# A change to a kernel

A Trainium2 kernel in raw Bass. Each change is traced through the code before it is run; then its result is given, and at the end why.

## The inputs

From the reference program:

~~~python
kernel_name = 'mk_adaln_ffn_d1_seqx_r8_1971d6'
~~~

The reference program's inputs, by name, type and shape:

~~~text
x: float32 [32, 128, 128]
fside_BxS_0: float32 [32, 128]
itok_BxSxS_0_4: int32 [32, 128, 128]
fside_BxSxS_0: float32 [32, 128, 128]
cond_2048: float32 [32, 256]
mask_BxS_ff1: float32 [32, 128]
mask_BxS_ff0: float32 [32, 128]
L0_cond_init_mem: float32 [1, 128]
L0_cond_w_qin: float32 [128, 128]
L0_cond_b_qin: float32 [128]
L0_cond_w_pl: float32 [128, 128]
L0_cond_b_pl: float32 [128]
L0_cond_w_pc: float32 [128, 128]
L0_cond_b_pc: float32 [128]
L0_cond_w_q: float32 [128, 384]
L0_cond_b_q: float32 [128]
L0_cond_w_k: float32 [128, 384]
L0_cond_b_k: float32 [128]
L0_cond_w_v: float32 [128, 384]
L0_cond_b_v: float32 [128]
L0_cond_w_pk: float32 [128, 128]
L0_cond_b_pk: float32 [128]
L0_cond_w_pv: float32 [128, 128]
L0_cond_b_pv: float32 [128]
L0_cond_w_mu: float32 [128, 256]
L0_cond_b_mu: float32 [128]
L0_cond_w_cb: float32 [128, 256]
L0_cond_b_cb: float32 [128]
L0_ffn_in_proj_w: float32 [384, 128]
L0_ffn_in_proj_b: float32 [384]
L0_ffn_out_proj_w: float32 [128, 128]
L0_ffn_out_proj_b: float32 [128]
L0_ffn_ln1_g: float32 [128]
L0_ffn_ln1_b: float32 [128]
L0_ffn_ln2_g: float32 [128]
L0_ffn_ln2_b: float32 [128]
L0_ffn_w_group: float32 [128, 4]
L0_ffn_b_group: float32 [4]
L0_ffn_w_expert: float32 [4, 128, 2]
L0_ffn_b_expert: float32 [4, 2]
L0_ffn_w1: float32 [8, 128, 256]
L0_ffn_b1: float32 [8, 256]
L0_ffn_w2: float32 [8, 256, 128]
L0_ffn_b2: float32 [8, 128]
~~~

## The kernel

This version passes the check below. Parts that the changes do not touch are left out, as marked.

~~~python
from contextlib import ExitStack
import numpy as np
import concourse.bass as bass
from concourse import mybir
F32 = mybir.dt.float32
BF16 = mybir.dt.bfloat16
I32 = mybir.dt.int32
ALU = mybir.AluOpType
ACT = mybir.ActivationFunctionType
AX_X = mybir.AxisListType.X
B, N, D = 32, 128, 128
TOK = B * N
GB = 4
G = B // GB
GT = GB * N
T_ITER = 4
TYPES = 4
ALPHA = 0.2
BIG = float(2.0 ** 53)
NPART = 3
QK = 2 * TYPES
GROUPS_E, EXPERTS, FF = 4, 8, 256
LOGITS = GROUPS_E + EXPERTS
WCOLS = {}
def _columns():
    at = 0
# ... lines 27 to 40 left out
HEADS = 16
HD = D // HEADS
VW = HD + 1
STRIP = 32
# ... lines 45 to 50 stand in the diff
SLOTS = TILES
COUNTED = 6
FIRST = -((EXPERTS * (N - 1) - COUNTED * GT) // N)
# ... lines 54 to 58 left out
EPS = 1e-5
# ... lines 60 to 67 stand in the diff
    return at
NC = _constants()
WORK = 17024
def shape_constants():
    c = np.zeros((128, NC), np.float32)
# ... lines 73 to 89 stand in the diff
    at["iota"][:] = np.arange(EXPERTS) - EXPERTS
    at["base"][:] = np.arange(EXPERTS) * REGION
    at["half"][:] = -0.5
    at["before"][:] = np.triu(np.ones((128, 128)), 1)
# ... lines 94 to 99 left out
def build(nc, x, xT, adj, mask, weights, rowvecs, consts, ids, w1, w2, b2, out):
    sorted_rows = nc.dram_tensor("sorted_rows", (DUMMY + N, ROW), F32, kind="Internal").ap()
    with ExitStack() as ctx:
        def sb(name, shape, dt=F32):
            return ctx.enter_context(nc.sbuf_tensor(name, shape, dt))
        def sem(name):
            return ctx.enter_context(nc.semaphore(name))
        x_t = sb("x_t", [128, TOK])
        ctx_t = sb("ctx_t", [128, TOK])
# ... lines 109 to 111 left out
        ident_h = sb("ident_h", [128, 128], BF16)
# ... lines 113 to 143 left out
        w_v = A(128, 2, GB, 2, D + QK)
        ck_w2 = A(128, T_ITER * B, TYPES)
        bk_w2 = A(128, T_ITER * B * TYPES)
# ... lines 147 to 149 left out
        w_x = A(128, B, D + TYPES + T_ITER * TYPES)
# ... lines 151 to 153 left out
        logit = A(128, GB, N)
        leaky = A(128, GB, N)
        expo = A(128, GB, N)
        prob = A(128, GB, N)
# ... lines 158 to 165 stand in the diff
        elu_e = sb("elu_e", [128, B])
        elu_s = sb("elu_s", [128, B])
        cmd = sb("cmd", [128, T_ITER, B])
        ck = sb("ck", [128, T_ITER * B])
        cv = sb("cv", [128, T_ITER, B])
        bq_w1 = sb("bq_w1", [128, TYPES])
        query_fold = sb("query_fold", [128, 3, TYPES])
# ... lines 173 to 180 stand in the diff
        inv = sb("inv", [128, GB])
        xc_s = Bf(128, 4, GT)
        v_a = Bf(128, 2, GB, VROW)
        nmp = Bf(128, 2, PER_R, N, dt=BF16)
# ... lines 185 to 239 left out
        turn = sb("turn", [128, EXPERTS])
# ... lines 241 to 270 left out
        def W(name, c=0, n=D):
            a = WCOLS[name][0] + c * D
            return w[:, a:a + n]
        def bias(name):
            a = WCOLS["bias"][0] + BIAS[name]
            return w[:, a:a + 1]
        def C(name):
            a, b = CCOLS[name]
            return cst[:, a:b]
# ... lines 280 to 282 left out
        def bank(name, shape, dt=F32):
            return ctx.enter_context(nc.psum_tensor(name, shape, dt))
# ... lines 285 to 296 stand in the diff
        ON = SC[:, 3, 0:N]
        Y0, Y1 = ST[:, 0, :], ST[:, 1, :]
        HB = ST[:, 2, 0:D + LOGITS]
        XT = [SC[:, 2, 0:D], SC[:, 1, 0:D]]
        HT = [ST[:, 0, 0:FF], SC[:, 0, 0:FF]]
        YB = [ST[:, 3, 0:D], SC[:, 3, 0:D]]
# ... lines 303 to 307 left out
        (z_chain, cmd_mm, cmd_ready, ck_mm, cv_mm, ck_ready,
         cv_ready, ckw2_ready, bkw2_ready, bqw1_ready, fold_mm, fold_ready, qfold_mm, kbias_mm,
         kbias_ready, qbias_mm, qbias_ready, consts_ready, wx_ready, wv_const) = (sem(n) for n in (
             "z_chain", "cmd_mm", "cmd_ready",
             "ck_mm", "cv_mm", "ck_ready", "cv_ready", "ckw2_ready", "bkw2_ready", "bqw1_ready", "fold_mm",
             "fold_ready", "qfold_mm", "kbias_mm", "kbias_ready", "qbias_mm", "qbias_ready",
             "consts_ready", "wx_ready", "wv_const"))
# ... lines 315 to 324 stand in the diff
        def S(name):
            if name not in sems:
                sems[name] = sem(name)
            return sems[name]
        STEPS = T_ITER * G
# ... lines 330 to 340 left out
        LAST = 6
# ... lines 342 to 351 stand in the diff
            eng.wait_ge(vx_mm, pair + 1)
            bs = slice(2 * pair, 2 * pair + 2)
            vb = V[:, 2 * (pair % 2):2 * (pair % 2) + 2, :]
            copy(vx[:, bs, :], vb[:, :, 0:D])
            copy(qkx[:, bs, :, 0:TYPES], vb[:, :, D:D + TYPES].unsqueeze(2).broadcast_to([128, 2, T_ITER, TYPES]))
            copy(qkx[:, bs, :, TYPES:QK], vb[:, :, D + TYPES:D + TYPES * (1 + T_ITER)]
                 .rearrange("p b (t i) -> p b t i", i=TYPES)).then_inc(read, 1)
        block = ctx.enter_context(nc.Block())
        @block.sync
        def _(sp):
# ... lines 362 to 365 left out
            sp.dma_start(x_t[:, :], xT).then_inc(in_x, 16)
# ... lines 367 to 413 left out
            for r in range(4):
# ... lines 415 to 420 stand in the diff
            pool.tensor_copy(w_x[:, :, D:D + TYPES],
                             query_fold[:, 0, :].unsqueeze(1).broadcast_to([128, B, TYPES])).then_inc(wx_ready, 1)
            for t in range(T_ITER):
# ... lines 424 to 429 left out
            def key_columns(t, g):
                pool.tensor_copy(w_v[:, g % 2, :, :, D + TYPES:D + QK],
                                 key_fold[:, 1:3, bass.ds(t, 1), g * GB:(g + 1) * GB, :]
                                 .rearrange("p c t b i -> p (t b) c i")).then_inc(wv_ready, 1)
# ... lines 434 to 436 left out
            for g in range(G):
                pool.wait_ge(vx_act, g + 1)
                pool.wait_ge(vx_dve, g + 1)
# ... lines 440 to 459 stand in the diff
            pool.memset(nmp[:, :, :, :], 0.0).then_inc(S("va_zero"), 1)
            pool.wait_ge(S("va_zero"), 1)
            for par in range(2):
                ones = v_a[:, par, :, 0:HEADS * VW].rearrange("p b (h c) -> p b h c", c=VW)[:, :, :, HD]
                pool.memset(ones, 1.0).then_inc(S("va_ones"), 1)
# ... lines 465 to 468 left out
                pool.tensor_tensor(rstd[:, :], ve[:, :], C("half"), ALU.pow).then_inc(S("rstd_ready"), 1)
            def rows_x1(p):
                pool.wait_ge(S("xn_ready"), p + 1)
                bc = lambda n: R(n).unsqueeze(1).broadcast_to([128, GB, D])
                row = rows[:, p % 2, :, :]
# ... lines 474 to 572 left out
        def _(pe):
            flat = "p a n -> p (a n)"
            pe.wait_ge(in_w, 16)
            pe.matmul(U[:, 0:B], W("qin"), w[:, WCOLS["fside"][0]:WCOLS["fside"][1]], start=True, stop=True)\
# ... lines 577 to 592 stand in the diff
                mm = pe.matmul(U[:, TYPES * c:TYPES * (c + 1)], W("wq", c),
                               w[:, WCOLS["w1t"][0]:WCOLS["w1t"][1]], start=True, stop=True)
            mm.then_inc(qfold_mm, 1)
# ... lines 596 to 604 stand in the diff
                if g >= 2:
                    pe.wait_ge(pl_done, g - 1)
                pe.matmul(TB[g % 2][:, :, :].rearrange(flat), W("pl"), x_t[:, g * GT:(g + 1) * GT],
                          start=True, stop=True).then_inc(pl_mm, 1)
            pe.wait_ge(wx_ready, 1 + T_ITER)
            pe.wait_ge(wv_const, 4)
            for b in range(B):
                if b % 2 == 0 and b >= GB:
                    pe.wait_ge(vx_act if b % GB == 0 else vx_dve, b // GB)
                mm = pe.matmul(V[:, b % GB, 0:D + TYPES * (1 + T_ITER)], x_t[:, b * N:(b + 1) * N], w_x[:, b, :],
# ... lines 615 to 737 stand in the diff
                    .then_inc(S("cond_mm"), 1)
            def query(g, out):
                pe.wait_ge(S("cond_ready"), g + 1)
                pe.matmul(out, W("wi", 0), xc_s[:, g % 4, :], start=True, stop=True).then_inc(S("query_mm"), 1)
            def key(g, out):
                pe.wait_ge(S("cond_ready"), g + 1)
                pe.matmul(out, W("wi", 1), xc_s[:, g % 4, :], start=True, stop=True).then_inc(S("key_mm"), 1)
            def value(g, out):
                for b in range(GB):
                    mm = pe.matmul(out[:, b * N:(b + 1) * N], xc_s[:, g % 4, b * N:(b + 1) * N], W("wi", 2),
                                   start=True, stop=True)
                mm.then_inc(S("value_mm"), 1)
            def scores(v):
                g, b = divmod(v, GB)
                if b == 0:
# ... lines 753 to 760 stand in the diff
                                   k_m[at, g % 2, :, b * N:(b + 1) * N], start=True, stop=True)
                    if r % 2:
                        mm.then_inc(S("s_mm"), 1)
            def turned_scores(v):
# ... lines 765 to 773 left out
                for r in range(ROWS_R):
                    at = slice(STRIP * r, STRIP * (r + 1))
                    mm = pe.matmul(ST[:, r, :], ones_h[at, :], rhs_m[at, v % 2, :], start=False, stop=True)
                    if r % 2:
                        mm.then_inc(S("st_mm"), 1)
            def turn_tops(v):
                pe.wait_ge(S("parts_chain"), 4 * (v + 1))
                for i in range(PER_R):
                    mm = pe.transpose(MT[:, i * N:(i + 1) * N], nmp[:, v % 2, i, :], ident_h[:, :])
# ... lines 783 to 942 left out
            for k in range(SLOTS + LAST - 1):
# ... lines 944 to 961 left out
                if 0 <= t < SLOTS:
# ... lines 963 to 971 left out
                    for f in range(2):
                        mm = pe.matmul(HT[t % 2][:, f * N:(f + 1) * N], w1_r[:, t % 4, f * 128:(f + 1) * 128],
                                       xt_s[:, t % 2, :], start=True, stop=True)
                    mm.then_inc(S("ht_mm"), 1)
                if k < SLOTS:
# ... lines 977 to 984 left out
# ... lines 985 to 991 stand in the diff
# ... lines 992 to 996 left out
            dve.tensor_scalar(q_base[:, :], elu_s[:, :], -1.0, None, ALU.add).then_inc(z_chain, 1)
# ... lines 998 to 1005 left out
            dve.tensor_copy(ident_h[:, :], C("ident")).then_inc(consts_ready, 1)
# ... lines 1007 to 1020 left out
            for i in range(TYPES):
                dve.tensor_scalar(penalty[:, :, i, :], adjs, float(i + 1), -BIG, ALU.not_equal, ALU.mult)\
                    .then_inc(pen_done, 1)
# ... lines 1024 to 1032 stand in the diff
            for pair in range(1, B // 2, 2):
                vx_out(dve.tensor_copy, dve, vx_dve, pair)
            def pl_times_pc(s, g):
                dve.wait_ge(pc_done, s + 1)
                dve.scalar_tensor_tensor(plpc[:, g % 2, :], PC[:, :], bias("pc"), pl_t[:, g * GT:(g + 1) * GT],
                                         ALU.add, ALU.mult).then_inc(plpc_done, 1)
# ... lines 1039 to 1050 left out
            def score_columns(s, t, g):
                dve.wait_ge(v_done, s + 1)
                dve.tensor_tensor(qk[:, :, :], V[:, :, D:D + QK],
# ... lines 1054 to 1146 stand in the diff
                dst = v_a[:, g % 2, :, 0:HEADS * VW].rearrange("p b (h c) -> p b h c", c=VW)
                for b in range(GB):
                    op = dve.tensor_tensor(dst[:, b, :, 0:HD],
                                           src[:, b * N:(b + 1) * N].rearrange("p (h c) -> p h c", c=HD),
                                           R("iv").rearrange("p (h c) -> p h c", c=HD), ALU.add)
                op.then_inc(S("value_ready"), 1)
# ... lines 1153 to 1199 left out
                dve.scalar_tensor_tensor(C("gdir"), Y1[:, 0:LOGITS], -1.0 / D, gsum[:, 0, :], ALU.mult, ALU.add)\
# ... lines 1201 to 1204 left out
                dve.tensor_scalar(gsum[:, 0, :], C("gdir"), bias("bo"), None, ALU.mult).then_inc(S("gate_consts"), 1)
# ... lines 1206 to 1234 left out
            def route(p, links):
                bc = lambda ap, n: ap.unsqueeze(2).broadcast_to([128, GB, n])
                per_batch = lambda ap, n: ap.unsqueeze(1).broadcast_to([128, GB, n])
                for n in links:
# ... lines 1239 to 1248 left out
                        op = dve.scalar_tensor_tensor(pick[:, :, :], dg[:, :, :], 0.0, per_batch(C("pref"), 4),
                                                      ALU.is_equal, ALU.mult)
# ... lines 1251 to 1268 left out
                        op = dve.tensor_tensor(oh_h[:, :, :], per_batch(C("iota"), EXPERTS), bc(ev[:, :], EXPERTS),
                                               ALU.is_equal)
# ... lines 1271 to 1290 left out
                    elif n == 21:
                        op = dve.tensor_reduce(slot[:, :], rk2[:, :, :], AX_X, ALU.add)
                    else:
                        op = dve.tensor_copy(slot_i[:, p % 2, :], slot[:, :])
# ... lines 1295 to 1301 stand in the diff
            dve.memset(cs_h[:, :], 0.0).then_inc(S("cs_zero"), 1)
# ... lines 1303 to 1345 left out
                then(dve.tensor_tensor(pad_at[:, :], cnt[:, :], C("base"), ALU.add))
# ... lines 1347 to 1457 left out
        def _(act):
            act.wait_ge(z_chain, 3)
            act.activation(elu_e[:, :], elu_n[:, :], ACT.Exp).then_inc(z_chain, 1)
# ... lines 1461 to 1473 stand in the diff
                    .then_inc(fold_ready if c < 2 else msg_evac, 1)
            act.wait_ge(qfold_mm, 1)
            act.activation(query_fold[:, :, :].rearrange("p c i -> p (c i)"), U[:, 0:3 * TYPES], ACT.Copy)\
                .then_inc(S("u_out"), 1)
            for g in range(G):
                act.wait_ge(pl_mm, g + 1)
                act.activation(pl_t[:, g * GT:(g + 1) * GT], TB[g % 2][:, :, :].rearrange("p a n -> p (a n)"),
                               ACT.Identity, bias=bias("pl")).then_inc(pl_done, 1)
            for pair in range(0, B // 2, 2):
                vx_out(act.copy, act, vx_act, pair)
            def probabilities_out(s):
                act.wait_ge(pt_done, s + 1)
                act.activation(prob_t[:, :, :], PT[:, :, :], ACT.Copy).then_inc(pt_evac, 1)
            def message_out(s, t, g):
                act.wait_ge(msg_done, s + 1)
                for b in range(GB):
                    scale = cv[:, bass.ds(t, 1), g * GB + b:g * GB + b + 1].rearrange("p t b -> p (t b)")
                    op = act.activation(msg_s[:, b * N:(b + 1) * N], M[:, b, :], ACT.Copy, scale=scale)
                op.then_inc(msg_evac, 1)
# ... lines 1493 to 1503 stand in the diff
                    act.wait_ge(pt_done, s)
# ... lines 1505 to 1518 stand in the diff
                    act.activation(ctx_t[:, g * GT:(g + 1) * GT], U[:, :], ACT.Identity, bias=bias("mu"))\
                        .then_inc(S("u_out"), 1)
                else:
                    act.wait_ge(ctx_done, G + s)
# ... lines 1523 to 1550 stand in the diff
            def query_out(g, src):
                act.wait_ge(S("query_mm"), g + 1)
                act.activation(q_s[:, g % 2, :], src, ACT.Identity, scale=float(HD) ** -0.5, bias=iq_s[:, :])\
                    .then_inc(S("query_ready"), 1)
            def key_out(g, src):
                act.wait_ge(S("key_mm"), g + 1)
                act.activation(k_s[:, g % 2, :], src, ACT.Identity, bias=bias("ik")).then_inc(S("key_ready"), 1)
            def mask_queries(g):
                act.wait_ge(S("query_ready"), g + 1)
# ... lines 1560 to 1691 left out
    qt, bqt, wes = a["fside_BxSxS_0"], a["mask_BxS_ff0"], a["cond_2048"]
# ... lines 1693 to 1724 left out
~~~

## The check

Each version is built for the chip and then run in the instruction-level simulator with its race detector on. The run must end, and the outputs must be finite and agree with the reference within bounds. A version can fail by a data race, a semaphore race, a deadlock, NaN or inf, wrong values, a read of memory that it has not written, or a refusal by the build. The simulator fills memory that was never written with NaN and refuses most reads of bytes that still belong to an earlier tile. The race detector takes semaphore waits and drains, with what follows from them, as order. Queue order serves between TensorE's matmuls and transposes, except in the row-tile case below; on another engine it does not order a compute instruction's write after an earlier compute instruction's read, whatever the distance. It also counts as data races, when nothing orders them, two engines on one PSUM bank and 32-partition quadrant, reads included; two matmuls from different row tiles of one tiling mode into one bank and quadrant; and two Pool instructions in which different Q7 cores both read or both write the same 16 partitions, the cores being counted from each operand's start partition. A wait on an engine's compute instruction covers its earlier compute instructions. Most reads of SBUF or PSUM bytes last written under another tensor's name are refused, padding included.

## Change 1, to the kernel above

~~~diff
--- before.py
+++ after.py
@@ -45,6 +45,7 @@
 ROWS_R = D // STRIP
 PER_R = HEADS // ROWS_R
 VROW = 192
+VPITCH = 176
 REGION = TOK + N
 ROW = 260
 TILES = TOK // N + EXPERTS - 1
@@ -60,8 +61,7 @@
 CCOLS = {}
 def _constants():
     at = 0
-    for name, n in (("ident", 128), ("gdir", LOGITS), ("ones", 128), ("kmask", 4), ("qind", 4), ("isq", 4), ("isk", 4),
-                    ("hmask", PER_R), ("pref", 4), ("iota", 8), ("base", 8), ("half", 4), ("before", 128),
+    for name, n in (("ident", 128), ("gdir", LOGITS), ("ones", 128), ("hmask", PER_R), ("pref", 4), ("iota", 8), ("base", 8), ("half", 4), ("before", 128),
                     ("start", 32), ("upto", 64), ("tile", 40), ("less", NPART - 1)):
         CCOLS[name] = (at, at + n)
         at += n
@@ -73,17 +73,6 @@
     at = {n: c[:, a:b] for n, (a, b) in CCOLS.items()}
     at["ident"][:] = np.eye(128)
     at["ones"][:] = 1.0
-    for row in range(128):
-        b, r = divmod(row, 32)
-        part, j = divmod(r, QK)
-        if part >= NPART:
-            continue
-        if j < TYPES:
-            at["qind"][row, j] = 1.0
-            at["isq"][row, b] = 1.0
-        else:
-            at["kmask"][row, j - TYPES] = 1.0
-            at["isk"][row, b] = 1.0
     for p in range(128):
         at["hmask"][p, p // HD % PER_R] = 1.0
     at["pref"][:] = np.arange(GROUPS_E, 0, -1)
@@ -158,8 +147,9 @@
         prob_t = A(128, GB, N)
         msg_s = A(128, GT)
         ctx_raw = A(128, GT)
-        t_rhs = sb("t_rhs", [128, TYPES, N], BF16)
-        t_lhs = sb("t_lhs", [128, GB, N], BF16)
+        spread = sb("spread", [128, 1 + TYPES, GB, STRIP], BF16)
+        turned = sb("turned", [128, 1 + TYPES, N], BF16)
+        units = sb("units", [128, GB * NPART * TYPES], BF16)
         q_base = sb("q_base", [128, B])
         elu_z = sb("elu_z", [128, B])
         elu_n = sb("elu_n", [128, B])
@@ -173,8 +163,7 @@
         qbias = sb("qbias", [128, TYPES])
         qk = sb("qk", [128, GB, QK])
         res1 = sb("res1", [128, GB, QK])
-        parts = sb("parts", [128, GB, 32], BF16)
-        sel_s = sb("sel_s", [128, N], BF16)
+        parts = sb("parts", [128, GB, NPART, QK], BF16)
         neg_top = sb("neg_top", [128, GB])
         shift = sb("shift", [128, GB])
         total = sb("total", [128, GB])
@@ -285,12 +274,14 @@
         SC = bank("SC", [128, ROWS_R, GT])
         ST = bank("ST", [128, ROWS_R, GT])
         four = lambda ap: ap.rearrange("p (a n) -> p a n", a=4)
-        T0, T1 = four(SC[:, 0, :]), four(SC[:, 1, :])
-        V = SC[:, 2:4, :].rearrange("p r (a c) -> p (r a) c", c=256)
-        PC, PT, M, U = ST[:, 0, :], four(ST[:, 1, :]), four(ST[:, 2, :]), ST[:, 3, :]
-        TB = [T0, T1]
-        SEL = PT[:, 0, 0:N // 2].bitcast(BF16)
-        X0, X1 = SC[:, 2, :], SC[:, 3, :]
+        TB = [four(SC[:, b, :]) for b in range(GB)]
+        wide_v = ST[:, 0:2, :].rearrange("p r c -> p (r c)")
+        V = wide_v[:, 0:GB * VPITCH].rearrange("p (a c) -> p a c", c=VPITCH)
+        SEL = wide_v[:, GB * VPITCH:2 * GT].bitcast(BF16)
+        PT = M = four(ST[:, 2, :])
+        PC = U = ST[:, 3, :]
+        M0, PT0, PC0 = four(SC[:, 2, :]), four(SC[:, 3, :]), ST[:, 2, :]
+        X0, X1 = ST[:, 0, :], ST[:, 1, :]
         OT = SC[:, 0, :]
         OQ = SC[:, 1, :]
         MT = SC[:, 2, 0:GT // 2].bitcast(BF16)
@@ -315,10 +306,10 @@
         pl_mm, pl_done, vx_mm, vx_act, vx_dve, pen_done = (sem(n) for n in (
             "pl_mm", "pl_done", "vx_mm", "vx_act", "vx_dve", "pen_done"))
         (pc_done, plpc_done, wv_ready, v_done, qk_done, hi_done, res1_done, mid_done, parts_done,
-         v_evac, sel_done, sel_copied, ops_done, t_done, red_done, top_done, shift_done, leaky_done, exp_done,
+         v_evac, sel_done, sel_copied, placed, t_done, red_done, top_done, shift_done, leaky_done, exp_done,
          inv_done, prob_done, pt_done, pt_evac, msg_done, msg_evac, mu_done, ctx_done) = (sem(n) for n in (
              "pc_done", "plpc_done", "wv_ready", "v_done", "qk_done", "hi_done", "res1_done", "mid_done",
-             "parts_done", "v_evac", "sel_done", "sel_copied", "ops_done", "t_done", "red_done",
+             "parts_done", "v_evac", "sel_done", "sel_copied", "placed", "t_done", "red_done",
              "top_done", "shift_done", "leaky_done", "exp_done", "inv_done", "prob_done", "pt_done",
              "pt_evac", "msg_done", "msg_evac", "mu_done", "ctx_done"))
         sems = {}
@@ -342,10 +333,11 @@
         def rounds(eng, step):
             with eng.Fori(0, T_ITER - 1) as t:
                 for g in range(G):
-                    step(t, g, True, True)
+                    step(t, g)
             for g in range(G):
-                s = (T_ITER - 1) * G + g
-                step(T_ITER - 1, g, s + 1 < STEPS, s + 2 < STEPS)
+                step(T_ITER - 1, g)
+        def ahead(t, g, k):
+            return not isinstance(t, int) or t * G + g + k < STEPS
         def after(t, g, k):
             return t + (g + k) // G, (g + k) % G
         def vx_out(copy, eng, read, pair):
@@ -415,6 +407,13 @@
                 sp.wait_ge(S(f"sent{r}"), 16 * len(range(r, SLOTS, 4)))
         @block.gpsimd
         def _(pool):
+            pool.memset(spread[:, :, :, :], 0.0).then_inc(S("spread_ready"), 1)
+            pool.wait_ge(S("spread_ready"), 1)
+            rows_of = lambda ap: ap[:, :, :, 0:NPART * QK].rearrange("p k b (n j) -> p k b n j", j=QK)
+            pool.memset(rows_of(spread)[:, 0, :, :, TYPES], 1.0).then_inc(S("spread_ready"), 1)
+            pool.memset(units[:, :], 1.0).then_inc(S("spread_ready"), 1)
+            for i in range(TYPES):
+                pool.memset(rows_of(spread)[:, 1 + i, :, :, i], 1.0).then_inc(S("spread_ready"), 1)
             pool.wait_ge(S("u_out"), 1)
             pool.wait_ge(fold_ready, 2)
             pool.wait_ge(msg_evac, 1)
@@ -440,20 +439,34 @@
                 bs = slice(g * GB, (g + 1) * GB)
                 pool.tensor_tensor(vx[:, bs, :], vx[:, bs, :], R("bv").unsqueeze(1).broadcast_to([128, GB, D]), ALU.add)\
                     .then_inc(S("vx_ready"), 1)
-            pool.wait_ge(v_done, 1)
-            key_columns(0, 2)
+            def place(s):
+                if not (isinstance(s, int) and s == 0):
+                    pool.wait_ge(sel_done, s)
+                pool.wait_ge(parts_done, s + 1)
+                queries = parts[:, :, :, 0:TYPES]
+                pool.tensor_tensor(rows_of(spread)[:, 0, :, :, 0:TYPES], queries,
+                                   units[:, :].rearrange("p (b n i) -> p b n i", b=GB, n=NPART), ALU.mult)                    .then_inc(placed, 1)
+                pool.tensor_copy(rows_of(spread)[:, 1:1 + TYPES, :, :, TYPES],
+                                 parts[:, :, :, TYPES:QK].rearrange("p b n i -> p i b n")).then_inc(placed, 1)
+            pool.wait_ge(S("spread_ready"), 3 + TYPES)
+            place(0)
+            for k in range(2, 5):
+                pool.wait_ge(v_done, k - 1)
+                key_columns(0, k)
+                place(k - 1)
             def masked_context(s, t, g):
                 pool.wait_ge(S("u_out"), s + 2)
                 cols = slice(g * GT, (g + 1) * GT)
                 pool.tensor_tensor(ctx_t[:, cols], ctx_raw[:, :], mask_b[:, cols], ALU.mult).then_inc(ctx_done, 1)
-            def step(t, g, front, ahead):
+            def step(t, g):
                 s = t * G + g
-                last_round = isinstance(t, int) and t == T_ITER - 1
-                if not (last_round and s + 3 >= STEPS):
-                    pool.wait_ge(v_done, s + 2)
-                    key_columns(*after(t, g, 3))
-                if not last_round:
+                if ahead(t, g, 5):
+                    pool.wait_ge(v_done, s + 4)
+                    key_columns(*after(t, g, 5))
+                if not isinstance(t, int):
                     masked_context(s, t, g)
+                if ahead(t, g, 4):
+                    place(s + 4)
             rounds(pool, step)
             pool.wait_ge(ctx_done, STEPS)
             pool.memset(v_a[:, :, :, :], 0.0).then_inc(S("va_zero"), 1)
@@ -577,16 +590,16 @@
                 .then_inc(z_chain, 1)
             pe.wait_ge(z_chain, 6)
             for t in range(T_ITER):
-                mm = pe.matmul(M[:, t, 0:B], W("qt", t), q_base[:, :], start=True, stop=True)
+                mm = pe.matmul(M0[:, t, 0:B], W("qt", t), q_base[:, :], start=True, stop=True)
             mm.then_inc(cmd_mm, 1)
             pe.wait_ge(cmd_ready, T_ITER)
             cmds = cmd[:, :, :].rearrange("p t b -> p (t b)")
-            pe.matmul(PT[:, 0, :], W("pk"), cmds, start=True, stop=True).then_inc(ck_mm, 1)
+            pe.matmul(PT0[:, 0, :], W("pk"), cmds, start=True, stop=True).then_inc(ck_mm, 1)
             pe.matmul(U[:, 0:N], W("pv"), cmds, start=True, stop=True).then_inc(cv_mm, 1)
             pe.wait_ge(in_w2, 16)
             pe.wait_ge(ckw2_ready, 1)
             folds = ck_w2[:, :, :].rearrange("p a i -> p (a i)")
-            for c, bk in enumerate((T0, T1, M)):
+            for c, bk in enumerate((TB[0], TB[1], M0)):
                 pe.matmul(bk[:, :, :].rearrange(flat), W("wk", c), folds, start=True, stop=True).then_inc(fold_mm, 1)
             pe.wait_ge(cv_ready, 1)
             for c in range(3):
@@ -596,9 +609,9 @@
             pe.wait_ge(in_c, 16)
             pe.wait_ge(ck_ready, 1)
             pe.wait_ge(bkw2_ready, 1)
-            pe.matmul(PT[:, :, :].rearrange(flat), C("ones"), bk_w2[:, :], start=True, stop=True).then_inc(kbias_mm, 1)
+            pe.matmul(PT0[:, :, :].rearrange(flat), C("ones"), bk_w2[:, :], start=True, stop=True).then_inc(kbias_mm, 1)
             pe.wait_ge(bqw1_ready, 1)
-            pe.matmul(PC[:, 0:TYPES], C("ones"), bq_w1[:, :], start=True, stop=True).then_inc(qbias_mm, 1)
+            pe.matmul(PC0[:, 0:TYPES], C("ones"), bq_w1[:, :], start=True, stop=True).then_inc(qbias_mm, 1)
             pe.wait_ge(in_x, 16)
             pe.wait_ge(fold_ready, 2)
             for g in range(G):
@@ -615,123 +628,130 @@
                                start=True, stop=True)
                 if b % 2:
                     mm.then_inc(vx_mm, 1)
-            def pc(s, g):
+            def pc(s, g, evac):
                 pe.wait_ge(ctx_done, s + 1)
-                pe.wait_ge(plpc_done, s)
+                if not (isinstance(s, int) and s == 0):
+                    pe.wait_ge(plpc_done, s)
+                pe.wait_ge(S("u_out"), evac)
                 pe.matmul(PC[:, :], W("pc"), ctx_t[:, g * GT:(g + 1) * GT], start=True, stop=True).then_inc(pc_done, 1)
-            def v_context(s, g, b):
+            def v_product(s, g):
                 pe.wait_ge(wv_ready, s + 1)
-                pe.wait_ge(qk_done, s)
-                pe.wait_ge(v_evac, s)
-                pe.matmul(V[:, b, 0:D + QK], ctx_t[:, g * GT + b * N:g * GT + (b + 1) * N],
-                          w_v[:, g % 2, b, 0, :], start=b % 2 == 0, stop=False)
-            def v_product(s, g):
+                if not (isinstance(s, int) and s == 0):
+                    pe.wait_ge(qk_done, s)
+                    pe.wait_ge(v_evac, s)
+                for b in range(GB):
+                    pe.matmul(V[:, b, 0:D + QK], ctx_t[:, g * GT + b * N:g * GT + (b + 1) * N],
+                              w_v[:, g % 2, b, 0, :], start=b in (0, 3), stop=False)
                 pe.wait_ge(plpc_done, s + 1)
                 for b in range(GB):
                     mm = pe.matmul(V[:, b, 0:D + QK], plpc[:, g % 2, b * N:(b + 1) * N],
-                                   w_v[:, g % 2, b, 1, :], start=False, stop=b % 2 == 1)
+                                   w_v[:, g % 2, b, 1, :], start=False, stop=b in (2, 3))
                 mm.then_inc(v_done, 1)
-            def sel(s):
-                pe.wait_ge(parts_done, s + 1)
-                if not (isinstance(s, int) and s < 2):
-                    pe.wait_ge(pt_evac, s - 1)
-                pe.transpose(SEL, parts[:, :, :].rearrange("p b r -> p (b r)"), ident_h[:, :]).then_inc(sel_done, 1)
-            def penalties(s, g, bs):
-                for b in bs:
-                    pe.wait_ge(red_done, s * GB + max(b - 1, 0))
-                    pe.matmul(TB[b % 2][:, :, :].rearrange(flat), ident_h[:, :],
+            def turn_parts(s):
+                pe.wait_ge(placed, 2 * s + 2)
+                if not (isinstance(s, int) and s == 0):
+                    pe.wait_ge(sel_copied, s)
+                for k in range(1 + TYPES):
+                    mm = pe.transpose(SEL[:, k * N:(k + 1) * N], spread[:, k, :, :].rearrange("p b r -> p (b r)"),
+                                      ident_h[:, :])
+                mm.then_inc(sel_done, 1)
+            def penalties(s, g):
+                if not (isinstance(s, int) and s == 0):
+                    pe.wait_ge(red_done, s)
+                for b in range(GB):
+                    pe.matmul(TB[b].rearrange(flat), ident_h[:, :],
                               penalty[:, g * GB + b, :, :].rearrange("p i m -> p (i m)"), start=True, stop=False)
-            def score_products(s, bs):
-                for b in bs:
-                    pe.matmul(TB[b % 2][:, :, :].rearrange(flat), t_lhs[:, b, :],
-                              t_rhs[:, :, :].rearrange("p i m -> p (i m)"), start=False, stop=True).then_inc(t_done, 1)
-            def first_scores(s, g):
-                pe.wait_ge(ops_done, s + 1)
-                score_products(s, (0, 1))
-            def last_scores(s, g):
-                pe.wait_ge(S("lhs_done"), s + 1)
-                for b in (2, 3):
-                    penalties(s, g, (b,))
-                    score_products(s, (b,))
+            def score_products(s):
+                pe.wait_ge(sel_copied, s + 1)
+                for b in range(GB):
+                    at = slice(STRIP * b, STRIP * (b + 1))
+                    mm = pe.matmul(TB[b].rearrange(flat), turned[at, 0, :],
+                                   turned[at, 1:1 + TYPES, :].rearrange("p i m -> p (i m)"), start=False, stop=True)
+                mm.then_inc(t_done, 1)
             def turn(s):
                 pe.wait_ge(prob_done, s + 1)
-                pe.wait_ge(sel_copied, STEPS if isinstance(s, int) and s + 1 == STEPS else s + 2)
+                pe.wait_ge(msg_evac, s + 1)
                 for b in range(GB):
                     mm = pe.transpose(PT[:, b, :], prob[:, b, :], C("ident"))
                 mm.then_inc(pt_done, 1)
             def message(s, g):
                 pe.wait_ge(pt_evac, s + 1)
                 pe.wait_ge(v_evac, s + 1)
-                pe.wait_ge(msg_evac, s + 1)
                 for b in range(GB):
                     mm = pe.matmul(M[:, b, :], v_s[:, g % 4, b, :], prob_t[:, b, :], start=True, stop=True)
                 mm.then_inc(msg_done, 1)
             def update_context(s, g):
                 pe.wait_ge(S("u_out"), s + 1)
+                pe.wait_ge(plpc_done, s + 5 if not isinstance(s, int) else min(s + 5, STEPS))
                 pe.matmul(U[:, :], W("mu", 0), ctx_t[:, g * GT:(g + 1) * GT], start=True, stop=False)
             def update_message(s, g):
                 pe.wait_ge(msg_evac, s + 2)
                 pe.matmul(U[:, :], W("mu", 1), msg_s[:, :], start=False, stop=True).then_inc(mu_done, 1)
             pe.wait_ge(qbias_ready, 1)
             pe.wait_ge(kbias_ready, 1)
-            pc(0, 0)
+            pc(0, 0, 1)
             pe.wait_ge(S("wv_query"), 2)
             pe.wait_ge(vx_act, B // GB)
             pe.wait_ge(vx_dve, B // GB)
-            for b in range(GB):
-                v_context(0, 0, b)
             v_product(0, 0)
-            pc(1, 1)
-            pe.wait_ge(consts_ready, 2)
-            sel(0)
-            for b in range(GB):
-                v_context(1, 1, b)
+            pc(1, 1, 1)
             v_product(1, 1)
+            pe.wait_ge(consts_ready, 1)
+            turn_parts(0)
+            pc(2, 2, 1)
             pe.wait_ge(pl_done, G)
             pe.wait_ge(pen_done, TYPES)
-            penalties(0, 0, (0, 1))
-            first_scores(0, 0)
-            last_scores(0, 0)
-            pe.wait_ge(sel_copied, 1)
-            sel(1)
-            penalties(1, 1, (0, 1))
-            pc(2, 2)
-            def step(t, g, front, ahead):
-                s, n, m = t * G + g, (g + 1) % G, (g + 2) % G
+            pe.wait_ge(msg_evac, 1)
+            penalties(0, 0)
+            score_products(0)
+            v_product(2, 2)
+            turn_parts(1)
+            pc(3, 3, 1)
+            penalties(1, 1)
+            score_products(1)
+            v_product(3, 3)
+            turn_parts(2)
+            pc(4, 4, 1)
+            turn(0)
+            message(0, 0)
+            penalties(2, 2)
+            turn_parts(3)
+            def step(t, g):
+                s = t * G + g
                 last_round = isinstance(t, int)
-                if front:
-                    first_scores(s + 1, n)
-                turn(s)
-                if front:
-                    last_scores(s + 1, n)
-                if last_round and g == G - 2:
-                    query(0, PC)
+                if ahead(t, g, 2):
+                    score_products(s + 2)
+                update_context(s, g)
+                update_message(s, g)
+                if ahead(t, g, 1):
+                    turn(s + 1)
+                if ahead(t, g, 4):
+                    v_product(s + 4, (g + 4) % G)
+                if ahead(t, g, 5):
+                    pc(s + 5, (g + 5) % G, s + 2)
+                if last_round and g == G - 4:
                     pe.wait_ge(v_evac, STEPS)
                     pe.wait_ge(qk_done, STEPS)
+                    pe.wait_ge(S("u_out"), STEPS - G + 2)
+                    cond(0, X0)
+                if last_round and g == G - 3:
+                    pe.wait_ge(sel_copied, STEPS)
+                    query(0, X1)
                     key(0, X0)
-                    value(0, X1)
+                if last_round and g == G - 2:
+                    pe.wait_ge(S("key_ready"), 1)
+                    value(0, X0)
+                    pe.wait_ge(S("query_ready"), 1)
+                    pe.wait_ge(S("u_out"), STEPS - G + 3)
+                    cond(1, X1)
                 if last_round and g == G - 1:
                     scores(0)
-                if ahead:
-                    for b in range(GB):
-                        v_context(s + 2, m, b)
-                    v_product(s + 2, m)
-                message(s, g)
-                if not (last_round and s + 3 >= STEPS):
-                    pc(s + 3, (g + 3) % G)
-                if ahead:
-                    sel(s + 2)
-                if ahead:
-                    penalties(s + 2, m, (0, 1))
-                update_context(s, g)
-                if last_round and g == G - 3:
-                    pe.wait_ge(plpc_done, STEPS)
-                    pe.wait_ge(S("u_out"), STEPS - G + 2)
-                    cond(0, PC)
-                if last_round and g == G - 1:
-                    pe.wait_ge(S("u_out"), STEPS - G + 3)
-                    cond(1, PC)
-                update_message(s, g)
+                if ahead(t, g, 1):
+                    message(s + 1, (g + 1) % G)
+                if ahead(t, g, 3):
+                    penalties(s + 3, (g + 3) % G)
+                if ahead(t, g, 4):
+                    turn_parts(s + 4)
             def cond(g, out):
                 pe.matmul(out, W("cb", 0), x_t[:, g * GT:(g + 1) * GT], start=True, stop=False)
                 pe.matmul(out, W("cb", 1), ctx_t[:, g * GT:(g + 1) * GT], start=False, stop=True)\
@@ -753,8 +773,7 @@
                     pe.wait_ge(S("query_ready"), g + 1)
                     pe.wait_ge(S("km_ready"), PER_R * (g + 1))
                 if v == 0:
-                    pe.wait_ge(red_done, STEPS * GB)
-                    pe.wait_ge(S("value_ready"), 1)
+                    pe.wait_ge(red_done, STEPS)
                 for r in range(ROWS_R):
                     at = slice(STRIP * r, STRIP * (r + 1))
                     mm = pe.matmul(SC[:, r, :], q_s[at, g % 2, b * N:(b + 1) * N],
@@ -985,7 +1004,6 @@
                     pe.transpose(XT[k % 2], tile_s[:, k % RING, 0:D], C("ident")).then_inc(S("xt_mm"), 1)
         @block.vector
         def _(dve):
-            dve.memset(parts[:, :, :], 0.0).then_inc(consts_ready, 1)
             dve.wait_ge(in_w, 16)
             dve.wait_ge(z_chain, 1)
             dve.tensor_scalar(elu_z[:, :], U[:, 0:B], bias("qin"), None, ALU.add).then_inc(z_chain, 1)
@@ -1024,9 +1042,9 @@
                 if i == 1:
                     dve.wait_ge(kbias_mm, 1)
                     dve.tensor_copy(kbias[:, :, :, :].rearrange("p t b i -> p (t b i)"),
-                                    PT[:, :, :].rearrange("p a n -> p (a n)")).then_inc(kbias_ready, 1)
+                                    PT0[:, :, :].rearrange("p a n -> p (a n)")).then_inc(kbias_ready, 1)
                     dve.wait_ge(qbias_mm, 1)
-                    dve.tensor_copy(qbias[:, :], PC[:, 0:TYPES]).then_inc(qbias_ready, 1)
+                    dve.tensor_copy(qbias[:, :], PC0[:, 0:TYPES]).then_inc(qbias_ready, 1)
             dve.wait_ge(in_mask, 16)
             dve.wait_ge(pen_done, TYPES)
             dve.tensor_scalar(ctx_t[:, :], mask_b[:, :], bias("init"), None, ALU.mult).then_inc(ctx_done, G)
@@ -1054,93 +1072,67 @@
                                   qkx[:, g * GB:(g + 1) * GB, bass.ds(t, 1), :].rearrange("p b t j -> p (b t) j"),
                                   ALU.add).then_inc(qk_done, 1)
                 dve.wait_ge(qk_done, s + 1)
-                dve.tensor_copy(parts[:, :, 0:QK], qk[:, :, :]).then_inc(hi_done, 1)
+                if not (isinstance(s, int) and s == 0):
+                    dve.wait_ge(placed, 2 * s)
+                dve.tensor_copy(parts[:, :, 0, :], qk[:, :, :]).then_inc(hi_done, 1)
             def score_parts(s):
                 dve.wait_ge(hi_done, s + 1)
-                dve.tensor_tensor(res1[:, :, :], qk[:, :, :], parts[:, :, 0:QK], ALU.subtract).then_inc(res1_done, 1)
+                dve.tensor_tensor(res1[:, :, :], qk[:, :, :], parts[:, :, 0, :], ALU.subtract).then_inc(res1_done, 1)
                 dve.wait_ge(res1_done, s + 1)
-                dve.tensor_copy(parts[:, :, QK:2 * QK], res1[:, :, :]).then_inc(mid_done, 1)
+                dve.tensor_copy(parts[:, :, 1, :], res1[:, :, :]).then_inc(mid_done, 1)
                 dve.wait_ge(mid_done, s + 1)
-                dve.tensor_tensor(parts[:, :, 2 * QK:3 * QK], res1[:, :, :], parts[:, :, QK:2 * QK], ALU.subtract)\
+                dve.tensor_tensor(parts[:, :, 2, :], res1[:, :, :], parts[:, :, 1, :], ALU.subtract)\
                     .then_inc(parts_done, 1)
             def v_out(s, g):
                 dve.tensor_tensor(v_s[:, g % 4, :, :], V[:, :, 0:D], vx[:, g * GB:(g + 1) * GB, :], ALU.add)\
                     .then_inc(v_evac, 1)
-            def score_rows(s):
-                dve.wait_ge(sel_done, s + 1)
-                if not (isinstance(s, int) and s == 0):
-                    dve.wait_ge(S("lhs_done"), s)
-                dve.tensor_copy(sel_s[:, :], SEL).then_inc(sel_copied, 1)
-            def score_operands(s):
-                dve.wait_ge(sel_copied, s + 1)
-                if not (isinstance(s, int) and s == 0):
-                    dve.wait_ge(t_done, s * GB)
-                for i in range(TYPES):
-                    dve.tensor_scalar(t_rhs[:, i, :], sel_s[:, :], C("kmask")[:, i:i + 1], C("qind")[:, i:i + 1],
-                                      ALU.mult, ALU.add)
-                for b in range(GB // 2):
-                    op = dve.tensor_scalar(t_lhs[:, b, :], sel_s[:, :], C("isq")[:, b:b + 1], C("isk")[:, b:b + 1],
-                                           ALU.mult, ALU.add)
-                op.then_inc(ops_done, 1)
-            def leaky_out(s, h):
-                bs = slice(2 * h, 2 * h + 2)
-                dve.wait_ge(red_done, s * GB + 2 * h + 2)
-                dve.scalar_tensor_tensor(leaky[:, bs, :], logit[:, bs, :], ALPHA, logit[:, bs, :], ALU.mult, ALU.max)\
+            def scores_out(s):
+                dve.wait_ge(t_done, s + 1)
+                dve.tensor_reduce(logit[:, :, :], SC[:, :, :].rearrange("p b (i m) -> p b m i", i=TYPES), AX_X, ALU.max)\
+                    .then_inc(red_done, 1)
+                dve.wait_ge(red_done, s + 1)
+                dve.tensor_reduce(neg_top[:, :], logit[:, :, :], AX_X, ALU.max, negate=True).then_inc(top_done, 1)
+                dve.scalar_tensor_tensor(leaky[:, :, :], logit[:, :, :], ALPHA, logit[:, :, :], ALU.mult, ALU.max)\
                     .then_inc(leaky_done, 1)
-            def scores_max(s, h):
-                for b in (2 * h, 2 * h + 1):
-                    dve.wait_ge(t_done, s * GB + b + 1)
-                    dve.tensor_reduce(logit[:, b, :], TB[b % 2][:, :, :].rearrange("p i m -> p m i"), AX_X, ALU.max)\
-                        .then_inc(red_done, 1)
-            def top(s, h):
-                bs = slice(2 * h, 2 * h + 2)
-                dve.wait_ge(red_done, s * GB + 2 * h + 2)
-                dve.tensor_reduce(neg_top[:, bs], logit[:, bs, :], AX_X, ALU.max, negate=True).then_inc(top_done, 1)
-            def top_out(s, h):
-                bs = slice(2 * h, 2 * h + 2)
-                dve.wait_ge(top_done, 2 * s + h + 1)
-                dve.scalar_tensor_tensor(shift[:, bs], neg_top[:, bs], ALPHA, neg_top[:, bs], ALU.mult, ALU.min)\
+                dve.wait_ge(top_done, s + 1)
+                dve.scalar_tensor_tensor(shift[:, :], neg_top[:, :], ALPHA, neg_top[:, :], ALU.mult, ALU.min)\
                     .then_inc(shift_done, 1)
-            def scores_out(s):
-                for h in range(2):
-                    scores_max(s, h)
-                    top(s, h)
-                    leaky_out(s, h)
-                    top_out(s, h)
             def inverse(s):
-                dve.wait_ge(exp_done, (s + 1) * GB)
+                dve.wait_ge(exp_done, s + 1)
                 dve.reciprocal(inv[:, :], total[:, :]).then_inc(inv_done, 1)
-            score_columns(0, 0, 0)
-            score_parts(0)
+            def columns(s, t, g):
+                score_columns(s, t, g)
+                score_parts(s)
+            columns(0, 0, 0)
             dve.wait_ge(S("vx_ready"), G)
             v_out(0, 0)
             pl_times_pc(1, 1)
-            score_rows(0)
-            score_operands(0)
-            score_columns(1, 0, 1)
-            score_parts(1)
+            columns(1, 0, 1)
+            v_out(1, 1)
+            pl_times_pc(2, 2)
             scores_out(0)
-            v_out(1, 1)
+            columns(2, 0, 2)
+            v_out(2, 2)
+            pl_times_pc(3, 3)
             inverse(0)
-            score_rows(1)
-            score_operands(1)
-            pl_times_pc(2, 2)
-            def step(t, g, front, ahead):
+            scores_out(1)
+            columns(3, 0, 3)
+            v_out(3, 3)
+            pl_times_pc(4, 4)
+            inverse(1)
+            def step(t, g):
                 s = t * G + g
-                tn, n = after(t, g, 2)
-                if front:
-                    scores_out(s + 1)
-                if ahead:
-                    score_columns(s + 2, tn, n)
-                    score_parts(s + 2)
-                    v_out(s + 2, n)
-                    score_rows(s + 2)
-                if front:
-                    inverse(s + 1)
-                if ahead:
-                    score_operands(s + 2)
-                if not (isinstance(t, int) and s + 3 >= STEPS):
-                    pl_times_pc(s + 3, (g + 3) % G)
+                tn, n = after(t, g, 4)
+                if ahead(t, g, 2):
+                    scores_out(s + 2)
+                if ahead(t, g, 4):
+                    columns(s + 4, tn, n)
+                if ahead(t, g, 5):
+                    pl_times_pc(s + 5, (g + 5) % G)
+                if ahead(t, g, 2):
+                    inverse(s + 2)
+                if ahead(t, g, 4):
+                    v_out(s + 4, n)
             def value_out(g, src):
                 dve.wait_ge(S("value_mm"), g + 1)
                 dve.wait_ge(S("va_ones"), 2)
@@ -1295,7 +1287,7 @@
                     op.then_inc(S("route_chain"), 1)
             rounds(dve, step)
             dve.wait_ge(in_bv, 16)
-            value_out(0, X1)
+            value_out(0, X0)
             dve.tensor_copy(before_h[:, :], C("before")).then_inc(S("halves_ready"), 1)
             dve.tensor_copy(ones_h[:, :], C("ones")).then_inc(S("halves_ready"), 1)
             dve.memset(cs[:, :], 0.0).then_inc(S("cs_zero"), 1)
@@ -1461,13 +1453,13 @@
             act.wait_ge(in_w, 16)
             act.wait_ge(cmd_mm, 1)
             for t in range(T_ITER):
-                act.activation(cmd[:, t, :], M[:, t, 0:B], ACT.Identity, bias=bias(f"qt{t}")).then_inc(cmd_ready, 1)
+                act.activation(cmd[:, t, :], M0[:, t, 0:B], ACT.Identity, bias=bias(f"qt{t}")).then_inc(cmd_ready, 1)
             act.wait_ge(ck_mm, 1)
-            act.activation(ck[:, :], PT[:, 0, :], ACT.Identity, bias=bias("pk")).then_inc(ck_ready, 1)
+            act.activation(ck[:, :], PT0[:, 0, :], ACT.Identity, bias=bias("pk")).then_inc(ck_ready, 1)
             act.wait_ge(cv_mm, 1)
             act.activation(cv[:, :, :].rearrange("p t b -> p (t b)"), U[:, 0:N], ACT.Identity, bias=bias("pv"))\
                 .then_inc(cv_ready, 1)
-            for c, bk in enumerate((T0, T1, M)):
+            for c, bk in enumerate((TB[0], TB[1], M0)):
                 act.wait_ge(fold_mm, c + 1)
                 act.activation(key_fold[:, c, :, :, :].rearrange("p t b i -> p (t b i)"),
                                bk[:, :, :].rearrange("p a n -> p (a n)"), ACT.Copy)\
@@ -1493,11 +1485,12 @@
             def exps(s):
                 if not (isinstance(s, int) and s == 0):
                     act.wait_ge(prob_done, s)
+                act.wait_ge(shift_done, s + 1)
+                act.wait_ge(leaky_done, s + 1)
                 for b in range(GB):
-                    act.wait_ge(shift_done, 2 * s + b // 2 + 1)
-                    act.wait_ge(leaky_done, 2 * s + b // 2 + 1)
-                    act.activation(expo[:, b, :], leaky[:, b, :], ACT.Exp, bias=shift[:, b:b + 1],
-                                   accum_out=total[:, b:b + 1]).then_inc(exp_done, 1)
+                    op = act.activation(expo[:, b, :], leaky[:, b, :], ACT.Exp, bias=shift[:, b:b + 1],
+                                        accum_out=total[:, b:b + 1])
+                op.then_inc(exp_done, 1)
             def probabilities(s):
                 act.wait_ge(inv_done, s + 1)
                 if not (isinstance(s, int) and s == 0):
@@ -1505,14 +1498,11 @@
                 for b in range(GB):
                     op = act.activation(prob[:, b, :], expo[:, b, :], ACT.Copy, scale=inv[:, b:b + 1])
                 op.then_inc(prob_done, 1)
-            def left_operands(s):
-                act.wait_ge(sel_copied, s + 1)
+            def parts_turned(s):
+                act.wait_ge(sel_done, s + 1)
                 if not (isinstance(s, int) and s == 0):
-                    act.wait_ge(t_done, s * GB)
-                for b in range(GB // 2, GB):
-                    op = act.activation(t_lhs[:, b, :], sel_s[:, :], ACT.Identity, scale=C("isq")[:, b:b + 1],
-                                        bias=C("isk")[:, b:b + 1])
-                op.then_inc(S("lhs_done"), 1)
+                    act.wait_ge(t_done, s)
+                act.activation(turned[:, :, :].rearrange("p k m -> p (k m)"), SEL, ACT.Copy).then_inc(sel_copied, 1)
             def context(s, t, g):
                 if isinstance(t, int) and t == T_ITER - 1:
                     act.wait_ge(mu_done, s + 1)
@@ -1523,28 +1513,33 @@
                     act.wait_ge(mu_done, s + 1)
                     act.activation(ctx_raw[:, :], U[:, :], ACT.Identity, bias=bias("mu")).then_inc(S("u_out"), 1)
             act.wait_ge(cv_ready, 1)
-            left_operands(0)
+            parts_turned(0)
+            parts_turned(1)
             exps(0)
-            left_operands(1)
             probabilities(0)
-            def step(t, g, front, ahead):
+            parts_turned(2)
+            probabilities_out(0)
+            exps(1)
+            probabilities(1)
+            def step(t, g):
                 s = t * G + g
-                probabilities_out(s)
-                if front:
-                    exps(s + 1)
+                last_round = isinstance(t, int)
                 message_out(s, t, g)
-                if front:
-                    probabilities(s + 1)
-                if ahead:
-                    left_operands(s + 2)
-                if isinstance(t, int) and g == G - 3:
-                    cond_out(0, PC)
-                if isinstance(t, int) and g == G - 2:
+                if ahead(t, g, 3):
+                    parts_turned(s + 3)
+                context(s, t, g)
+                if ahead(t, g, 1):
+                    probabilities_out(s + 1)
+                if ahead(t, g, 2):
+                    exps(s + 2)
+                    probabilities(s + 2)
+                if last_round and g == G - 4:
+                    cond_out(0, X0)
+                if last_round and g == G - 3:
+                    query_out(0, X1)
                     key_out(0, X0)
-                    query_out(0, PC)
-                if isinstance(t, int) and g == G - 1:
-                    cond_out(1, PC)
-                context(s, t, g)
+                if last_round and g == G - 2:
+                    cond_out(1, X1)
             def cond_out(g, src):
                 act.wait_ge(S("cond_mm"), g + 1)
                 act.activation(xc_s[:, g % 4, :], src, ACT.Identity, bias=bias("cb")).then_inc(S("cond_ready"), 1)
~~~

### Trace

1. Hunks in order, with no judgement yet.
- Constants: VPITCH = 176 is added; the columns kmask, qind, isq and isk go, with the loop that filled them.
- SBUF: t_rhs, t_lhs and sel_s go; spread, turned and units come; parts becomes [128, GB, NPART, QK].
- PSUM names: TB is SC banks 0-3. V and SEL lie in `wide_v` (ST banks 0-1). PT and M share ST bank 2, PC and U share ST bank 3. M0, PT0 and PC0 serve the prologue; X0 and X1 are ST banks 0 and 1.
- Semaphores: ops_done becomes placed; red_done, t_done, exp_done and shift_done count once per step.
- `rounds` and `ahead`: the step takes (t, g).
- Pool: memsets of spread and units, `place`, and key columns five steps ahead.
- PE: prologue banks, `pc`, `v_product`, `turn_parts`, `penalties`, row-tiled `score_products`, a new step order, and waits at `scores`.
- DVE: the parts memset goes; `score_columns`, `scores_out` and the step order change.
- ACT: M0 and PT0 reads, `exps`, `parts_turned`, and the step order.

2. New PSUM layout in numbers. GT is 512 and GB is 4, so `wide_v` has 1024 fp32 columns: bank ST0 is 0-511 and ST1 is 512-1023. V[:, a] starts at 176a, thus 0, 176, 352, 528. In the prologue a matmul writes D + TYPES * (1 + T_ITER) = 148 columns: 0-147, 176-323, 352-499, 528-675. No matmul straddles a bank. Slots 0, 1 and 2 lie in ST0 and slot 3 in ST1. SEL is 704-1023: 320 words, 640 bf16, exactly 5 x 128, all in ST1. The sizes agree.

3. Do the accumulation flags of `v_product` follow that split? The first pass has `start=b in (0, 3)`, the first matmul in each bank; slots 1 and 2 find clear bits and overwrite. The second pass has start=False and accumulates. No transpose into SEL falls between the two passes in PE order. The Trainium skill's PSUM page says a clear removes bits and not data, so an earlier SEL survives a later start. This closes on `start=b in (0, 3), stop=False`.

4. Do the row tiles of `score_products` collide? Tile b reads partitions 32b to 32b+31 and writes TB[b], SC bank b. Different row tiles go to different banks. The identity matmul of `penalties` uses all 128 rows and precedes in PE order. Contraction rows 24-31 of each strip hold zero from `pool.memset(spread[:, :, :, :], 0.0)`, so turned has defined bytes there.

5. Are new bytes written before they are read? spread and units are waited for by `pool.wait_ge(S("spread_ready"), 3 + TYPES)`: 1 + 1 + 1 + 4 = 7 increments. parts is written in all three NPART slots by `score_columns` and `score_parts` before parts_done. ident_h now gives consts_ready its single increment, which `pe.wait_ge(consts_ready, 1)` matches. Each holds.

6. Does the prologue deadlock? PE `turn_parts(2)` needs placed = 6, hence `place(2)`, which needs parts_done = 3 from `columns(2, 0, 2)`. DVE reaches that after `scores_out(0)`, which needs t_done = 1, already issued by PE. ACT `parts_turned(2)` needs sel_done = 3 and t_done = 2; PE issues both before `turn(0)`. `v_product(3, 3)` needs wv_ready = 4, which the Pool gives after v_done = 2, provided the two initial key columns are in the omitted lines. No cycle appears.

7. The vx prologue also uses V, and its loop is unchanged. The old V was `SC[:, 2:4, :]` with pitch 256: slots 0 and 1 in one bank, slots 2 and 3 in the next, so each pair of batches had its own bank. Now slot 2 sits with slots 0 and 1. Does anything keep PE out of ST0 while a pair there is copied? PE:
 `if b % 2 == 0 and b >= GB:` `pe.wait_ge(vx_act if b % GB == 0 else vx_dve, b // GB)`.
First trip:
- b = 0 and b = 1 write slots 0 and 1 (ST0); vx_mm becomes 1.
- ACT runs `vx_out` for pair 0: `eng.wait_ge(vx_mm, pair + 1)` is a wait for 1, then it reads V[:, 0:2] in ST0.
- b = 2 has b < GB, so no wait; PE writes slot 2, columns 352-499, also ST0.
Nothing orders that write with the ACT read; both follow b = 1.

8. Next trip. b = 3 makes vx_mm 2, and DVE copies pair 1, V[:, 2:4], reading slot 2 in ST0 and slot 3 in ST1. b = 4 waits only vx_act >= 1, which is ACT's pair 0, and writes slot 0 in ST0. DVE's read of slot 2 may still run: vx_dve is not waited for until b = 6. Then ACT's pair 2 (vx_mm >= 3) reads ST0 with no order against DVE's pair 1 read. A middle trip, b = 16, is alike: it waits vx_act >= 4 while DVE may be on pair 7 in ST0. For the last group, b = 28 waits vx_act >= 7, and pair 13 on DVE stays unordered with it. The later `pe.wait_ge(vx_act, B // GB)` and `pe.wait_ge(vx_dve, B // GB)` come only after the loop.

9. Could a quadrant difference save this? Every access spans all 128 partitions, so all four quadrants are shared. The Trainium skill's PSUM page says a pair of different engines in one bank and quadrant raises the collision even at disjoint columns, reads against reads included. The check counts it as a data race.

10. The main loop shares ST1 too: ACT reads SEL there for `parts_turned(s + 3)`, whose waits are sel_done and t_done. PE's `v_product(s + 4)` writes V slot 3 in ST1 after waits on wv_ready, qk_done, v_evac and plpc_done. Those do not all imply ACT's SEL copy is finished in the printed order, since `turn_parts(s + 3)` came one step earlier. PE's `score_products(s + 2)` waits only sel_copied = s + 3, one short. This is a second likely conflict.

11. Weighing: no build fault or cycle was found. The vx prologue conflict holds in the order relation on every schedule and is met before the rounds begin; the SEL conflict is later. The forecast is a data race on PSUM bank ST0 between PE's b = 2 write and ACT's pair 0 read.

Verdict before the run: it fails with a data race (chance of passing: 4 in 100).

### Result

The version failed with a data race.

~~~text
PsumBankConflict: PSUM bank conflict (core 0): Activation READ(ST) and the earlier PE WRITE(ST) both use PSUM bank 4, partitions 0-31, and nothing orders them: the earlier instruction is PE instruction #26 and engine Activation is only synchronized with PE instructions through #25.
Prior Instruction I-1936 :  PE Matmult out=[dt.float32@ST_set+352:[[2048, 128], [1, 148]]] in=[dt.float32@room_w_set+10664:[[17024, 128], [1, 148]], dt.float32@x_t_set+256:[[4096, 128], [1, 128]]] start_tensor_calc=True stop_tensor_calc=True tile_size=(128, 128) tile_position=(0, 0) 
Current Instruction I-8776 : ACT TensorCopy wait:S[vx_mm]>=1 out=[dt.float32@room_v_set+4096:[[8192, 128], [1, 256]]] in=[dt.float32@ST_set:[[2048, 128], [176, 2], [1, 128]]] 
~~~

## Trying a fix

Step 7 found this fault: `ST_set+352` with `x_t_set+256` is PE's b = 2 write, instruction #26; ACT's pair 0 copy waits `vx_mm` >= 1, through #25. Bank 4 is ST0. Pairs need separate banks; step 10's shared ST1 needs `sel_copied` and `v_evac` waits.

~~~diff
--- before.py
+++ after.py
@@ -279,4 +279,5 @@
         V = wide_v[:, 0:GB * VPITCH].rearrange("p (a c) -> p a c", c=VPITCH)
         SEL = wide_v[:, GB * VPITCH:2 * GT].bitcast(BF16)
+        V_PAIRS = wide_v.rearrange("p (a c) -> p a c", c=GT // 2)
         PT = M = four(ST[:, 2, :])
         PC = U = ST[:, 3, :]
@@ -344,5 +345,5 @@
             eng.wait_ge(vx_mm, pair + 1)
             bs = slice(2 * pair, 2 * pair + 2)
-            vb = V[:, 2 * (pair % 2):2 * (pair % 2) + 2, :]
+            vb = V_PAIRS[:, 2 * (pair % 2):2 * (pair % 2) + 2, :]
             copy(vx[:, bs, :], vb[:, :, 0:D])
             copy(qkx[:, bs, :, 0:TYPES], vb[:, :, D:D + TYPES].unsqueeze(2).broadcast_to([128, 2, T_ITER, TYPES]))
@@ -625,5 +626,5 @@
                 if b % 2 == 0 and b >= GB:
                     pe.wait_ge(vx_act if b % GB == 0 else vx_dve, b // GB)
-                mm = pe.matmul(V[:, b % GB, 0:D + TYPES * (1 + T_ITER)], x_t[:, b * N:(b + 1) * N], w_x[:, b, :],
+                mm = pe.matmul(V_PAIRS[:, b % GB, 0:D + TYPES * (1 + T_ITER)], x_t[:, b * N:(b + 1) * N], w_x[:, b, :],
                                start=True, stop=True)
                 if b % 2:
@@ -648,6 +649,7 @@
                                    w_v[:, g % 2, b, 1, :], start=False, stop=b in (2, 3))
                 mm.then_inc(v_done, 1)
-            def turn_parts(s):
+            def turn_parts(s, products):
                 pe.wait_ge(placed, 2 * s + 2)
+                pe.wait_ge(v_evac, products)
                 if not (isinstance(s, int) and s == 0):
                     pe.wait_ge(sel_copied, s)
@@ -698,5 +700,5 @@
             v_product(1, 1)
             pe.wait_ge(consts_ready, 1)
-            turn_parts(0)
+            turn_parts(0, 2)
             pc(2, 2, 1)
             pe.wait_ge(pl_done, G)
@@ -706,15 +708,15 @@
             score_products(0)
             v_product(2, 2)
-            turn_parts(1)
+            turn_parts(1, 3)
             pc(3, 3, 1)
             penalties(1, 1)
             score_products(1)
             v_product(3, 3)
-            turn_parts(2)
+            turn_parts(2, 4)
             pc(4, 4, 1)
             turn(0)
             message(0, 0)
             penalties(2, 2)
-            turn_parts(3)
+            turn_parts(3, 4)
             def step(t, g):
                 s = t * G + g
@@ -727,4 +729,5 @@
                     turn(s + 1)
                 if ahead(t, g, 4):
+                    pe.wait_ge(sel_copied, s + 4)
                     v_product(s + 4, (g + 4) % G)
                 if ahead(t, g, 5):
@@ -752,5 +755,5 @@
                     penalties(s + 3, (g + 3) % G)
                 if ahead(t, g, 4):
-                    turn_parts(s + 4)
+                    turn_parts(s + 4, s + 5)
             def cond(g, out):
                 pe.matmul(out, W("cb", 0), x_t[:, g * GT:(g + 1) * GT], start=True, stop=False)
~~~

`V_PAIRS` puts ACT's pairs in ST0 and DVE's in ST1, where the old waits suffice. In the rounds, transposes into SEL now follow DVE's reads of V, and the next V product follows ACT's SEL copy. The counts 2, 3, 4, 4 and s + 5 match products already issued, and the waits close no cycle in the printed order. The main risk is another hidden race, perhaps where left-out attention lines reuse ST after the `value_ready` wait went. Chance of passing: 77 in 100.

The patched version passed the check.

The pass confirms that the whole patch clears the check; it was not run on a chip. It cures the fault: `V_PAIRS` gives each pair its own bank again. The main rounds keep the new layout. The `sel_copied` and `v_evac` waits give up the overlap of a V product with ACT's SEL copy, and of SEL's transposes with `v_out`. No run tested either wait alone, so the need for them rests on the code.

## Why change 1 failed

The check's rule, which the Trainium skill's PSUM page also states, is that two engines may not be on one PSUM bank and 32-partition quadrant unordered, even at disjoint columns.

Before the change, the pitch of 256 in `SC[:, 2:4, :]` gave each pair its own bank, so the unchanged waits of `vx_out` and the PE loop were enough. The pitch of 176 puts slot 2 into ST0 beside slots 0 and 1, and those waits do not order PE's b = 2 write against ACT's copy of pair 0.

The same rule covers ST1 in the rounds. SEL's transposes there must follow DVE's reads of V, and the next V product must follow ACT's SEL copy. `placed` covers `score_columns` of the same step but not the later `v_out`.

A chip would be exposed too: the skill page reports `PSUM_COLLISION`, with readers mostly getting wrong data, when the accesses overlap. Whether these two overlap in time was not run.

The trace in hindsight. The forecast was right. Step 7 decided it, and steps 8 and 9 recount correctly. Steps 5 and 6 rested on left-out lines for the `consts_ready` count and the two initial key columns; the patched version ran to its end, so those waits were met there. Step 10's second fault was not reached in the failing run. By the code it stands, since `sel_copied` of s + 3 does not cover `parts_turned(s + 3)`; the patched version waits for s + 4 before `v_product(s + 4)`. Step 10 did not name a further pair in ST1: `turn_parts(s + 4)` writes SEL with no order against DVE's `v_out(s + 4)`. The patched version orders it with `v_evac`. No run showed either conflict by itself.

To carry over. When a change moves or repacks PSUM slots, recompute which 2 KiB bank and which quadrants each slot falls in, and recheck every loop, edited or not, whose semaphores assumed that slots used by different engines with no order between them, reads included, did not share a bank and quadrant.
